# A change to a kernel

A Trainium2 kernel in raw Bass. Each change is traced through the code before it is run; then its result is given, and at the end why.

## The inputs

From the reference program:

~~~python
kernel_name = 'mk_recurrent_d2_jaxref_r8_7eb036'
~~~

The reference program's inputs, by name, type and shape:

~~~text
L0_attn_x: float32 [32, 256, 128]
L0_attn_Wq: float32 [128, 128]
L0_attn_Wk: float32 [128, 128]
L0_attn_Wv: float32 [128, 128]
L0_attn_Wo: float32 [128, 128]
L0_ffn_centroids: float32 [8, 128]
L0_ffn_ln_g: float32 [8, 128]
L0_ffn_ln_b: float32 [8, 128]
L0_ffn_W1: float32 [8, 128, 512]
L0_ffn_b1: float32 [8, 512]
L0_ffn_W2: float32 [8, 512, 128]
L0_ffn_b2: float32 [8, 128]
L1_attn_w_r: float32 [128, 128]
L1_attn_w_k: float32 [128, 128]
L1_attn_w_v: float32 [128, 128]
L1_attn_w_g: float32 [128, 128]
L1_attn_w_o: float32 [128, 128]
L1_attn_time_maa_k: float32 [128]
L1_attn_time_maa_v: float32 [128]
L1_attn_time_maa_r: float32 [128]
L1_attn_time_maa_g: float32 [128]
L1_attn_time_decay: float32 [16]
L1_attn_time_faaaa: float32 [16]
L1_attn_ln_g: float32 [128]
L1_attn_ln_b: float32 [128]
L1_ffn_gate_w: float32 [128, 8]
L1_ffn_gate_b: float32 [8]
L1_ffn_w1: float32 [8, 128, 512]
L1_ffn_b1: float32 [8, 512]
L1_ffn_w2: float32 [8, 512, 128]
L1_ffn_b2: float32 [8, 128]
~~~

## The kernel

This version passes the check below. Parts that the changes do not touch are left out, as marked.

~~~python
from collections import namedtuple
from contextlib import ExitStack
import concourse.bass as bass
from concourse import mybir
ALU = mybir.AluOpType
ACT = mybir.ActivationFunctionType
F32 = mybir.dt.float32
I32 = mybir.dt.int32
U32 = mybir.dt.uint32
AX = mybir.AxisListType
P = 128
B, L, D = 32, 256, 128
TOK = B * L
# ... lines 14 to 17 left out
E, F = 8, 512
FC = F // P
HEADS, HN = 16, 8
SLOT = 256
HALVES = SLOT // P
CHOICES = (1, 2)
WHOLE = tuple(TOK * c // SLOT - 1 for c in CHOICES)
SINGLES = E + 1
FIRST_SINGLE, PERIOD = 7, (4, 8)
TILES = tuple(n + SINGLES for n in WHOLE)
# ... lines 28 to 34 stand in the diff
YB = 4
PT, PAIRS = 2 * GT, G // 2
GOT_BEFORE = 16 * PAIRS // YB
# ... lines 38 to 41 left out
HUGE = 3.0e38
ENGINES = 5
WB = 4
# ... lines 45 to 51 stand in the diff
REGION = TOK + SLOT
REGION_BLOCKS = REGION // P
ROOT_AFTER = (None, None, None, 2, 6)
# ... lines 55 to 58 left out
C_B1 = (0, E * FC)
C_LNG = 2 * E * FC
# ... lines 61 to 65 left out
class Steps:
    def __init__(self, sem, per=0):
        self.sem, self.per, self.base, self.n = sem, per, 0, 0
    def at(self, i):
        assert self.n in (0, self.per), (self.n, self.per)
        self.base, self.n = i * self.per, 0
    def one(self):
        self.n += 1
        return 1
    def all(self):
        return self.base + self.n
# ... lines 77 to 86 stand in the diff
    return table[:, first:first + n * SINGLES].rearrange("p (a b) -> p a b", b=n)[:, :, n - 1]
def of_whole(table, numbers, la):
    n = PERIOD[la]
    first = FIRST_SINGLE + 1 - n
    pieces = [(table[:, 0:first], numbers[:, 0:first])] if first else []
    return pieces + [(table[:, first:first + n * SINGLES].rearrange("p (a b) -> p a b", b=n)[:, :, 0:n - 1],
                      numbers[:, first:first + (n - 1) * SINGLES].rearrange("p (a b) -> p a b", b=n - 1))]
def program(nc, a, out):
    with ExitStack() as ctx:
        def sb(name, shape, dt=F32):
            return ctx.enter_context(nc.sbuf_tensor(name, shape, dt))
        def sem(name):
            return ctx.enter_context(nc.semaphore(name))
        X = sb("X", [P, NT, D])
        XN_ROWS = sb("XN_ROWS", [P, NT, ROW])
        XN, TAG = XN_ROWS[:, :, 0:D], XN_ROWS[:, :, D:ROW]
        S = sb("S", [P, NT, D])
        XN2 = sb("XN2", [P, NT, D])
        KV = [XN2[:, par * NT // 2:(par + 1) * NT // 2, :].rearrange("p a b -> p (a b)") for par in range(2)]
        TOEP = sb("TOEP", [P, HEADS, 2 * P])
        COLS = sb("COLS", [P, P])
        IDENT = sb("IDENT", [P, P])
        UPPER = sb("UPPER", [P, P])
        ONES = sb("ONES", [P, P])
        BLOCK = sb("BLOCK", [P, D + HEADS])
        ZERO4 = sb("ZERO4", [P, 1])
# ... lines 113 to 119 stand in the diff
        TU = sb("TU", [P, HEADS])
        LW = sb("LW", [P, HEADS])
        WVM = sb("WVM", [P, HEADS])
        GB = sb("GB", [P, E])
        GWT = sb("GWT", [P, E])
        WA = sb("WA", [P, 4, D])
        WT = sb("WT", [P, 5, D])
        B2 = sb("B2", [P, E, D])
        MX = sb("MX", [P, 2, NT])
        IDX = sb("IDX", [P, NT])
        CNT = sb("CNT", [P, 5, E])
        TE = sb("TE", [P, MAXT], I32)
        TEF = sb("TEF", [P, MAXT])
        TR = sb("TR", [P, MAXT], I32)
# ... lines 134 to 136 left out
        WTS = sb("WTS", [P, 3, NT])
        ARENA = sb("ARENA", [P, WORDS])
        def carve(space=None, begin=0):
            space = ARENA if space is None else space
            at, words = [begin], space.shape[-1]
            def take(*shape):
                n = 1
                for s in shape:
                    n *= s
                v = space[:, at[0]:at[0] + n]
                at[0] += n
                assert at[0] <= words, at[0]
                if len(shape) == 2:
                    v = v.rearrange("p (a b) -> p a b", a=shape[0])
                if len(shape) == 3:
                    v = v.rearrange("p (a b c) -> p a b c", a=shape[0], b=shape[1])
                return v
            return take
# ... lines 155 to 161 stand in the diff
        passed = sem("passed")
        td_in = sem("td_in")
        cols_in = sem("cols_in")
        params_in = sem("params_in")
        wa_in = sem("wa_in")
        wv_meaned = sem("wv_meaned")
        b2_in = sem("b2_in")
        rows_zeroed = sem("rows_zeroed")
        consts_made = sem("consts_made")
        pool_steps = sem("pool_steps")
        cols_turned = sem("cols_turned")
        cols_kept = sem("cols_kept")
        zero_filled = [sem(f"zero_filled{i}") for i in range(2)]
        ranks_kept = sem("ranks_kept")
        slots_made = sem("slots_made")
        tiles_made = sem("tiles_made")
        singles_made = sem("singles_made")
        lw_made = sem("lw_made")
        exp_made = sem("exp_made")
        toep_cut = sem("toep_cut")
        x_in = [sem(f"x_in{i}") for i in range(4)]
        empty_made = sem("empty_made")
        expo_made = sem("expo_made")
        tails_filled = sem("tails_filled")
        counts_made = sem("counts_made")
        out_done = sem("out_done")
        def some(layer, names):
            names = names.split()
            return namedtuple("Sems", names)(*(sem(f"{n}_{layer}") for n in names))
# ... lines 191 to 193 left out
        D0 = some("d0", "sent0 sent1")
        E0 = some("e0", "scaled summed")
        table_steps = sem("table_steps")
# ... lines 197 to 204 stand in the diff
        CB = [some(la, "u_steps u_made silu_made post_steps x_made") for la in range(2)]
        AT = some("a0", "turned xt_made qkv_made ek_made eq_made v_made phi_steps phi_made "
                        "aug_made masked num_made out_steps out_made o_turned ot_kept s_made s_kept")
# ... lines 208 to 210 left out
        def rounds(eng, first, count, body, ways=2, turns=1):
            with eng.Fori(0, count // (ways * turns)) as it:
# ... lines 213 to 221 stand in the diff
        def arrive(sp):
            sp.sem_inc(phase_done, 1)
        def barrier(eng, n):
            eng.drain().then_inc(phase_done, 1)
            eng.wait_ge(phase_done, ENGINES * n)
        def row(arr, g, j):
            return arr[:, bass.ds(g * GT + j, 1), :].rearrange("p a d -> p (a d)")
        def grp(arr, g):
            return arr[:, bass.ds(g * GT, GT), :]
        t1 = carve(XN2[:].rearrange("p a d -> p (a d)"))
        EMPTY = t1(FILL * ROW)
        TAIL = t1(E, 2, ROW)
# ... lines 234 to 263 left out
        A_XT = [t3(GT, P) for _ in range(LEAD)]
# ... lines 265 to 267 left out
        A_KF = [t3(GT, D) for _ in range(2)]
        A_VA = [t3(GT, D + HEADS) for _ in range(2)]
        A_QF = [t3(GW) for _ in range(2)]
# ... lines 271 to 273 left out
        A_OT = t3(GW)
        A_ND = PS[:, 5:7, :].rearrange("p b (j c) -> p (b j) c", j=2)
# ... lines 276 to 284 stand in the diff
        F_Y = [t4(HALVES, D) for _ in range(2)]
        F_PAR = [t4(FC + 2) for _ in range(2)]
        F_B2 = [t4(D) for _ in range(2)]
        F_Z = [t4(HALVES, D) for _ in range(2)]
        F_U = [t4(HALVES, D) for _ in range(2)]
        t7 = carve()
        M_Y = [t7(PT, D) for _ in range(PAIRS)]
        M_T = [t7(PT, P) for _ in range(2)]
        M_ST = [t7(PT, 6) for _ in range(4)]
        M_SM = [t7(9, PT) for _ in range(4)]
        t5 = carve()
        C_Y = [t5(2 * GT, D) for _ in range(YB)]
        C_G = [t5(GT, D) for _ in range(2)]
# ... lines 298 to 314 left out
        def load_b2(sp, la):
            src = a[f"L{la}_ffn_b2"].rearrange("(o e) d -> o (e d)", o=1).to_broadcast([P, E * D])
            sp.dma_start(B2[:].rearrange("p e d -> p (e d)"), src).then_inc(b2_in, 16)
        def load_hidden(sp, la, e, q):
            w1 = a["L1_ffn_w1" if la else "L0_ffn_W1"]
            sp.dma_start(F_W1[q], w1.rearrange("e d f -> d e f")[:, bass.ds(e, 1), :]
                         .rearrange("p e f -> p (e f)")).then_inc(w_in[q], 16)
        def load_result(sp, la, e, q):
            w2 = a["L1_ffn_w2" if la else "L0_ffn_W2"]
# ... lines 324 to 330 stand in the diff
            def load(i, par, use):
                hold(sp, RW.turned, i + 1)
                sp.dma_start(R_XS[par], grp(XN, i)).then_inc((RW.xs_in0, RW.xs_in1)[par], 16)
            for i in range(2):
# ... lines 335 to 350 stand in the diff
                else:
                    hold(sp, f.xf_made, t + CREDIT - WB + 1)
                load_rows(sp, la, t, q)
                sp.wait_ge(f.h_made, t + CREDIT - WB + 1)
# ... lines 355 to 370 stand in the diff
                sp.wait_ge((f.y_out0, f.y_out1)[t % 2], stored(la, t))
        def sp_fetch_y(sp):
            def fetch(g):
# ... lines 374 to 376 left out
                for i in range(CHOICES[1]):
                    rows = ybuf[i * TOK:(i + 1) * TOK, :].rearrange("(i p j) d -> p i j d", p=P, j=PT)
                    sp.dma_start(C_Y[q][:, i * GT:(i + 1) * GT, :],
                                 rows[:, g // 2, g % 2 * GT:(g % 2 + 1) * GT, :]).then_inc(got[q], 16)
            def store(g):
# ... lines 382 to 399 left out
        def pool_dispatch(pool):
# ... lines 401 to 409 left out
            def cut_heads(heads):
                for h in heads:
                    pool.wait_ge(exp_made, h + 1)
                    d = TOEP[:, h, 0:P]
                    pool.affine_select(out=d, in_=d, compare_op=ALU.is_ge, fill=0.0, base=-1,
                                       pattern=[[1, P]], channel_multiplier=-1).then_inc(toep_cut, 1)
# ... lines 416 to 423 left out
        def pe_norm(pe):
            s = LNS
            def turn(i):
                pe.wait_ge(s.xn_made, i + 1)
                if i >= 2:
                    pe.wait_ge(s.xt_made, i - 1)
                for j in range(PT):
                    last = pe.transpose(PS[:, 2 * (i % 2) + j // GT, j % GT * P:(j % GT + 1) * P],
                                        XN[:, i * PT + j, :], IDENT[:])
                last.then_inc(s.xn_turned, 1)
# ... lines 434 to 452 left out
        def pe_linear_attention(pe):
            def turn(g):
                pe.wait_ge(N0.xn_made, g + 1)
                if g >= LEAD:
                    pe.wait_ge(N0.lg_kept, g)
                for j in range(GT):
                    last = pe.transpose(PS[:, TURN_BANKS[g], j * P:(j + 1) * P], XN[:, g * GT + j, :], IDENT[:])
                last.then_inc(AT.turned, 1)
            def ranks(p, bank):
                pe.wait_ge(N0.onehot_made, p + 1)
                at = PS[:, bank, P // 2:P]
# ... lines 464 to 522 left out
            def body(g):
                par = g % 2
                if g + 1 < G:
                    project(g + 1)
                if g == 0:
                    pe.wait_ge(N0.lg_kept, LEAD)
                sums(g, par)
                if g > 0:
                    turn_back(g - 1)
                if g + LEAD < G:
                    turn(g + LEAD)
                if g == G - 3:
                    totals()
                apply(g, par)
                if g > 0:
                    final(g - 1)
                if g + LEAD < G:
                    logits(g + LEAD)
# ... lines 541 to 555 left out
        def pe_experts(pe, la, last_turn=None, last_final=None):
            f, n = FF[la], TILES[la]
# ... lines 558 to 560 left out
            loads = LOADS_BEFORE[la]
            def turn(t, q, use):
                par = q % 2
                if la == 0:
                    pe.wait_ge(E0.scaled, t + 1)
                else:
# ... lines 567 to 573 stand in the diff
                par = q % 2
# ... lines 575 to 581 stand in the diff
                last.then_inc(f.h_made, 1)
            def result(t, q, use):
# ... lines 584 to 600 stand in the diff
            turn(1, 1, 0)
            if la:
                pe.wait_ge(RW.s_kept, CREDIT + G - 1)
            hidden(0, 0, 0)
            if la:
                last_turn()
                turn(2, 2, 0)
# ... lines 608 to 617 stand in the diff
            def turn(g, par, use):
                pe.wait_ge(xs_in[par], 16 * (use + 1))
                pe.wait_ge(RW.xt_made, g)
                if not (isinstance(g, int) and g < 2):
                    pe.wait_ge(RW.g_kept, g - 1)
                for j in range(GT):
                    last = pe.transpose(PS[:, 0, j * P:(j + 1) * P], R_XS[par][:, j, :], IDENT[:])
                last.then_inc(RW.turned, 1)
            def project_kvr(g, first=False):
# ... lines 627 to 629 left out
                if not first:
# ... lines 631 to 640 left out
            def project_g(g):
                pe.wait_ge(RW.xt_made, g + 2 if not isinstance(g, int) or g + 2 <= G else G)
# ... lines 643 to 668 left out
            def turn_back(g):
                pe.wait_ge(RW.yn_made, g + 1)
                pe.wait_ge(RW.yg_made, g)
                pe.wait_ge(RW.k_kept, g + 3 if not isinstance(g, int) or g + 3 <= G else G)
                pe.wait_ge(RW.kv_added, g + 3 if not isinstance(g, int) or g + 3 <= G else G)
# ... lines 674 to 676 left out
            def final(g):
                pe.wait_ge(RW.yg_made, g + 1)
                pe.wait_ge(RW.v_kept, g + 4 if not isinstance(g, int) or g + 4 <= G else G)
# ... lines 680 to 683 left out
            def body(g, par, use, has=(1, 1, 1, 1)):
                chunk(g, par, 0)
                if not has[1]:
                    pe.wait_ge(ranks_kept, 1)
                chunk(g, par, 1)
                if has[2]:
                    project_kvr(g + 1, not has[0])
                chunk(g, par, 2)
                if has[0]:
                    final(g - 2)
                if has[3]:
                    turn(g + 2, par, use + 1)
                chunk(g, par, 3)
                if has[2]:
                    project_g(g + 1)
                if has[1]:
                    turn_back(g - 1)
# ... lines 701 to 714 left out
        def act_merge(act):
# ... lines 716 to 719 left out
            def apply(i):
                act.wait_ge(s.rs_made, i + 1)
                for j in range(PT):
                    last = nc.scalar.activation(XN[:, i * PT + j, :], X[:, i * PT + j, :], ACT.Identity,
                                                scale=M_SM[i % 4][:, 7, j:j + 1], bias=M_SM[i % 4][:, 8, j:j + 1])
# ... lines 725 to 740 left out
        def act_linear_attention(act):
# ... lines 742 to 782 left out
            def decays(heads):
                act.wait_ge(lw_made, 2)
                act.wait_ge(expo_made, 1)
                for h in heads:
                    nc.scalar.activation(TOEP[:, h, :], EXPO, ACT.Exp, scale=LW[:, h:h + 1]).then_inc(exp_made, 1)
            def body(g):
                if g + 1 < G:
                    exps(g + 1, (g + 1) % 2)
                if g > 0:
                    keep_out(g - 1)
                if g + LEAD < G:
                    keep_turned(g + LEAD)
                if g > 0:
                    keep_s(g - 1)
                if g + LEAD + 1 < G:
                    normalize(g + LEAD + 1)
                if g + LEAD < G:
                    keep_logits(g + LEAD)
                for b in range(3, len(BATCHES)):
                    if g == ROOT_AFTER[b]:
                        root(b)
                if 2 <= g < 10:
                    decays(range(2 * (g - 2), 2 * (g - 1)))
# ... lines 806 to 824 left out
            for g in range(G):
                body(g)
            keep_out(G - 1)
            keep_s(G - 1)
        def act_experts(act, la, func, last_affine=None, last_keep=None):
            f = FF[la]
            act.sem_inc(f.hid_made, CREDIT)
# ... lines 832 to 843 stand in the diff
                for c in range(FC):
                    last = nc.scalar.activation(
                        F_H[par][:, c, 0:n], PS[:, 2 + 2 * par + c // 2, (c % 2) * SLOT:(c % 2) * SLOT + n],
                        func, bias=F_PAR[par][:, c:c + 1])
# ... lines 848 to 875 stand in the diff
                act.wait_ge(got[q], GOT_BEFORE + 16 * CHOICES[1] * (use + 1))
                act.wait_ge(b.u_made, g + CREDIT - 1)
                for j in range(GT):
                    last = nc.scalar.activation(PS[:, q % 2, j * D:(j + 1) * D], C_Y[q][:, j, :], ACT.Identity,
                                                scale=WTS[:, 0, bass.ds(g * GT + j, 1)])
                last.then_inc(w0_made, 1)
            def silu(g, par):
                act.wait_ge(b.u_made, g + CREDIT + 1)
                act.wait_ge(b.post_steps, g + CREDIT - 1)
                nc.scalar.activation(PS[:, C_SILU + par, :], PS[:, C_TOTAL + par, :], ACT.Silu).then_inc(b.silu_made, 1)
            def body(g, q, use):
                first_choice(g, q, use)
                silu(g - 1, (q - 1) % 2)
# ... lines 889 to 897 left out
        def act_recurrence(act):
# ... lines 899 to 940 left out
            def body(g, par, use, has=(1, 1, 1, 1)):
                if has[1]:
                    squares(g - 1, 1 - par)
                if has[2]:
                    keep_kvr(g + 1, 1 - par)
                if has[1]:
                    roots(g - 1)
                if has[0]:
                    keep_s(g - 2)
                if has[3]:
                    keep_turned(g + 2, par)
                if has[1]:
                    affine(g - 1)
                if has[2]:
                    gates(g + 1, 1 - par, not has[1])
# ... lines 956 to 965 left out
        def variance_stages(v, s, k, st, sm):
            def sums():
                v.wait_ge(s.ln_steps, k.all())
                v.tensor_tensor(sm[:, 0, :], st[:, :, 1], st[:, :, 4], ALU.add).then_inc(s.ln_steps, k.one())
                v.tensor_tensor(sm[:, 1, :], st[:, :, 1], st[:, :, 4], ALU.subtract)
                v.tensor_tensor(sm[:, 2, :], st[:, :, 2], st[:, :, 5], ALU.add).then_inc(s.ln_steps, k.one())
            def squares():
                v.wait_ge(s.ln_steps, k.all())
                v.scalar_tensor_tensor(out=sm[:, 3, :], in0=sm[:, 1, :], scalar=D / 4.0, in1=sm[:, 1, :],
                                       op0=ALU.mult, op1=ALU.mult).then_inc(s.ln_steps, k.one())
                v.tensor_scalar(sm[:, 0, :], sm[:, 0, :], 0.5, None, ALU.mult).then_inc(s.ln_steps, k.one())
            def both():
                v.wait_ge(s.ln_steps, k.all())
                v.tensor_tensor(sm[:, 4, :], sm[:, 2, :], sm[:, 3, :], ALU.add).then_inc(s.ln_steps, k.one())
# ... lines 980 to 984 left out
        def dve_norm(v):
# ... lines 986 to 992 left out
            def variances(b):
# ... lines 994 to 1001 left out
                v.tensor_tensor(sm[2], st[:, :, 2], st[:, :, 5], ALU.add).then_inc(s.ln_steps, k.one())
                v.wait_ge(s.ln_steps, k.all())
                v.scalar_tensor_tensor(out=sm[3], in0=sm[1], scalar=D / 4.0, in1=sm[1], op0=ALU.mult, op1=ALU.mult)
                v.tensor_scalar(sm[MEAN], sm[0], 0.5, None, ALU.mult).then_inc(s.ln_steps, k.one())
                v.wait_ge(s.ln_steps, k.all())
                v.tensor_tensor(sm[4], sm[2], sm[3], ALU.add).then_inc(s.ln_steps, k.one())
                v.wait_ge(s.ln_steps, k.all())
                v.tensor_scalar(sm[1], sm[4], LN_EPS / D, LN_EPS * LN_EPS, ALU.mult, ALU.add)
                v.tensor_scalar(sm[VAR], sm[4], 1.0 / D, LN_EPS, ALU.mult, ALU.add).then_inc(s.rt_steps, kr.one())
# ... lines 1011 to 1013 left out
            def scales(b):
# ... lines 1015 to 1017 left out
                v.reciprocal(N_SM[:, RS:RS + 2, tiles], N_SM[:, SD:SD + 2, tiles]).then_inc(s.rt_steps, kr.one())
# ... lines 1019 to 1023 left out
            def step(ins):
                ins.then_inc(s.rt_steps, kr.one())
                v.wait_ge(s.rt_steps, kr.all())
            def choose(p):
                tiles = slice(p * PT, (p + 1) * PT)
                lg, eq, code = D_LG[:, tiles, :], D_EQ[:, tiles, :], D_CODE[:, tiles, :]
                best, first = MX[:, 0, tiles], IDX[:, tiles]
# ... lines 1031 to 1089 left out
        def dve_merge(v, choose):
# ... lines 1091 to 1098 left out
            def moments(i):
# ... lines 1100 to 1103 left out
                last.then_inc(s.ln_steps, k.one())
# ... lines 1105 to 1114 left out
            def logits(i):
                v.wait_ge(s.logits_made, i + 1)
                v.tensor_tensor(pair(LG, i), PS[:, 4 + i % 2, 0:PT * E].rearrange("p (t e) -> p t e", e=E),
                                GB[:].unsqueeze(1).to_broadcast([P, PT, E]), ALU.add).then_inc(s.lg_kept, 1)
# ... lines 1119 to 1135 left out
        def dve_route(v):
            c, r = CHOICES[1], RT
            k = Steps(r.rt_steps)
            def step(ins):
                ins.then_inc(r.rt_steps, k.one())
                v.wait_ge(r.rt_steps, k.all())
            def choose(first, n):
# ... lines 1143 to 1145 left out
                for i in range(c):
                    at = IDX if i else TAG[:, :, 1]
# ... lines 1148 to 1212 left out
        def dve_linear_attention(v):
            kp, ko = Steps(AT.phi_steps, 2), Steps(AT.out_steps, 2)
            stats, variances, scales, choose, count, slots, begins, tiles = dve_norm(v)
            def phi(g, par):
# ... lines 1217 to 1219 left out
                v.tensor_scalar(A_E, A_E, 1.0, None, ALU.min).then_inc(AT.phi_steps, kp.one())
                v.wait_ge(AT.eq_made, g + 1)
                v.tensor_scalar(A_E2, A_E2, 1.0, None, ALU.min).then_inc(AT.phi_steps, kp.one())
# ... lines 1223 to 1234 left out
            def divide(g):
                ko.at(g)
                v.wait_ge(AT.num_made, g + 1)
                v.tensor_scalar(A_DD, A_DEN, DEN_EPS, None, ALU.add).then_inc(AT.out_steps, ko.one())
                v.wait_ge(AT.out_steps, ko.all())
                v.reciprocal(A_DD, A_DD).then_inc(AT.out_steps, ko.one())
# ... lines 1241 to 1245 left out
            def body(g):
                for b in range(3, len(BATCHES)):
                    if g == ROOT_AFTER[b] + 1:
                        scales(b)
                mask(g)
                if g + 1 < G:
                    phi(g + 1, (g + 1) % 2)
                if g % 2 == 0:
                    if g < G - 2:
                        slots(g // 2)
                else:
                    if g < G - 3:
                        count((g + 1) // 2)
                    if g == G - 3:
                        slots(PAIRS - 1)
                if g == G - 1:
                    begins()
                divide(g)
                if g == G - 1:
                    tiles()
                if g % 2 == 0 and g // 2 + 1 < PAIRS:
                    choose(g // 2 + 1)
                    if g == G - 4:
                        count(PAIRS - 1)
                for i in STATS_IN.get(g, ()):
                    last = stats(i)
                    if i + 1 == BATCHES[batch_of(i)][1]:
                        last.then_inc(N0.ln_steps, 1)
                        variances(batch_of(i))
                if 8 <= g < 12:
                    for h in range(4 * (g - 8), 4 * (g - 7)):
                        v.wait_ge(toep_cut, h + 1)
                        v.scalar_tensor_tensor(out=TOEP[:, h, 0:P], in0=IDENT[:], scalar=TU[:, h:h + 1],
                                               in1=TOEP[:, h, 0:P], op0=ALU.mult, op1=ALU.add)
# ... lines 1280 to 1304 left out
        def dve_experts(v, la, last_normalize=None, last_gate=None):
# ... lines 1306 to 1308 left out
            def table(ins):
                ins.then_inc(table_steps, ks.one())
                v.wait_ge(table_steps, ks.all())
            def ends():
                base = 2.0 * WHOLE[la]
# ... lines 1314 to 1344 left out
            def singles():
                tef = of_singles(TEF, la)
                v.tensor_reduce(H_PART[:, 0, 0:SINGLES], H_PAST, AX.X, ALU.add)
                table(v.tensor_scalar(tef, H_TE, float(E - 1), None, ALU.min))
                v.tensor_copy(of_singles(TE, la), tef)
                table(v.scalar_tensor_tensor(out=H_PART[:, 1, 0:SINGLES], in0=ITILE[:, 0:SINGLES], scalar=2.0 * WHOLE[la],
                                             in1=H_PART[:, 0, 0:SINGLES], op0=ALU.add, op1=ALU.add))
                v.tensor_copy(of_singles(TR, la), H_PART[:, 1, 0:SINGLES]).then_inc(singles_made, 1)
            kd = Steps(f.dst_steps, 3 if la else 1)
            v.sem_inc(f.xf_made, CREDIT)
            v.sem_inc(f.y_kept, CREDIT)
            if la == 0:
                v.sem_inc(E0.summed, CREDIT)
# ... lines 1358 to 1387 stand in the diff
                    v.tensor_copy(F_PAR[par][:, FC + 1:FC + 2], COLS[:, bass.ds(e + C_LNB, 1)])
                v.tensor_copy(F_PAR[par][:, 0:FC], COLS[:, bass.ds(e * FC + C_B1[la], FC)]
                              ).then_inc(f.par_made, 1)
                destinations(t, q, use)
# ... lines 1392 to 1398 stand in the diff
                                    ALU.mult, ALU.add).then_inc(f.xf_made, 1)
                else:
                    v.tensor_copy(xf, ps).then_inc(f.xf_made, 1)
# ... lines 1402 to 1412 stand in the diff
                    return
                hold(v, f.y_kept, t + 1)
                v.tensor_copy(F_B2[par], b2.rearrange("p e d -> p (e d)")).then_inc(f.b2_made, 1)
            def result(t, q, use):
                par = q % 2
# ... lines 1418 to 1426 stand in the diff
                    return
# ... lines 1428 to 1436 stand in the diff
                if t == 2:
                    past()
                if t == 3:
                    singles()
            if la:
                hold(v, tiles_made, 1)
                chosen = [inputs(0, 0, 0)]
                last_normalize()
                chosen.append(inputs(1, 1, 0))
                last_gate()
            else:
# ... lines 1448 to 1456 stand in the diff
            v.sem_inc(b.post_steps, CREDIT)
            def total(g, q):
                par = q % 2
                v.wait_ge(w0_made, g + 1)
                v.wait_ge(b.silu_made, g - 1 if not isinstance(g, int) else max(g - 1, 0))
                for j in range(GT):
                    y = slice(j * D, (j + 1) * D)
                    last = v.scalar_tensor_tensor(out=PS[:, C_TOTAL + par, y], in0=C_Y[q][:, GT + j, :],
                                                  scalar=WTS[:, 1, bass.ds(g * GT + j, 1)], in1=PS[:, par, y],
# ... lines 1466 to 1473 left out
            def body(g, q, use):
                total(g, q)
                gated(g - 1, (q - 1) % 2)
# ... lines 1477 to 1488 left out
        def dve_recurrence(v, route):
# ... lines 1490 to 1541 left out
            def inverses(g):
                kc.at(g)
                v.wait_ge(RW.sd_made, g + 1)
                v.wait_ge(RW.r_kept, g + 3 if not isinstance(g, int) or g + 3 <= G else G)
                v.reciprocal(PS[:, 3, 0:64], R_SM[:, 2, :]).then_inc(RW.gn_steps, kc.one())
            def normalize(g, par):
                v.wait_ge(RW.gn_steps, kc.all())
                v.tensor_tensor(R_YN.rearrange("p t (h m) -> p h t m", m=HN),
                                R_Y[par].rearrange("p (h t m) -> p h t m", t=GT, m=HN),
                                PS[:, 3, 0:64].rearrange("p (h t) -> p h t", t=GT).unsqueeze(3)
                                .to_broadcast([P, HEADS, GT, HN]), ALU.mult).then_inc(RW.yn_made, 1)
            def last_normalize():
# ... lines 1554 to 1557 left out
                v.tensor_tensor(R_YN.rearrange("p t (h m) -> p h t m", m=HN),
                                R_Y[(G - 1) % 2].rearrange("p (h t m) -> p h t m", t=GT, m=HN),
                                inv.rearrange("p (h t) -> p h t", t=GT).unsqueeze(3)
                                .to_broadcast([P, HEADS, GT, HN]), ALU.mult).then_inc(RW.yn_made, 1)
# ... lines 1562 to 1570 left out
            def body(g, par, use, has=(1, 1, 1, 1)):
                before, other = has[1], 1 - par
                if has[2]:
                    mixes(g + 1, other)
                products(g, par, 0)
                total(g, par, 0)
                products(g, par, 1)
                if before:
                    sum_squares(g - 1)
                total(g, par, 1)
                products(g, par, 2)
                if has[2]:
                    last_products(g + 1, other)
                if before:
                    inverses(g - 1)
                total(g, par, 2)
                if before:
                    normalize(g - 1, other)
                products(g, par, 3)
                total(g, par, 3)
                if before:
                    gate(g - 1, other)
                if has[3]:
                    differences(g + 2, par)
                if isinstance(g, int) and g == 1:
                    route.tiles()
# ... lines 1597 to 1610 left out
        def _(sp):
            row = lambda n: a[n].rearrange("(o d) -> o d", o=1)
            sp.dma_start(TD[:], row("L1_attn_time_decay").to_broadcast([P, HEADS])).then_inc(td_in, 16)
# ... lines 1614 to 1634 left out
            sp.dma_start(GB[:], row("L1_ffn_gate_b").to_broadcast([P, E])).then_inc(params_in, 16)
            sp.dma_start(TU[:], row("L1_attn_time_faaaa").to_broadcast([P, HEADS])).then_inc(params_in, 16)
# ... lines 1637 to 1684 left out
        def _(pool):
            k = Steps(pool_steps)
            def made(ins):
                ins.then_inc(pool_steps, k.one())
                pool.wait_ge(pool_steps, k.all())
            made(pool.memset(TAIL, 0.0))
            made(pool.memset(ONES[:], 1.0))
            made(pool.affine_select(out=IDENT[:], in_=ONES[:], compare_op=ALU.is_equal, fill=0.0, base=0,
                                    pattern=[[1, P]], channel_multiplier=-1))
            made(pool.affine_select(out=UPPER[:], in_=ONES[:], compare_op=ALU.is_gt, fill=0.0, base=0,
                                    pattern=[[1, P]], channel_multiplier=-1))
            bv = BLOCK[:, 0:D].rearrange("p (h n) -> p h n", n=HN)
            ov = ONES[:].rearrange("p (h n) -> p h n", n=HN)
            made(pool.affine_select(out=bv, in_=ov, compare_op=ALU.is_ge, fill=0.0, base=0,
                                    pattern=[[-HN, HEADS], [0, HN]], channel_multiplier=1))
            made(pool.affine_select(out=bv, in_=bv, compare_op=ALU.is_ge, fill=0.0, base=HN - 1,
                                    pattern=[[HN, HEADS], [0, HN]], channel_multiplier=-1))
            made(pool.affine_select(out=BLOCK[:, D:D + HEADS], in_=ONES[:, 0:HEADS], compare_op=ALU.is_ge, fill=0.0,
                                    base=0, pattern=[[-HN, HEADS]], channel_multiplier=1))
            made(pool.affine_select(out=BLOCK[:, D:D + HEADS], in_=BLOCK[:, D:D + HEADS], compare_op=ALU.is_ge,
                                    fill=0.0, base=HN - 1, pattern=[[HN, HEADS]], channel_multiplier=-1))
# ... lines 1706 to 1712 stand in the diff
            made(pool.iota(TAG[:, :, 0].rearrange("p (i j) -> p i j", j=PT), [[P * PT, PAIRS], [1, PT]], base=0,
                           channel_multiplier=PT, allow_small_or_imprecise_dtypes=True))
            for i, eps in enumerate((LN_EPS, DEN_EPS, GN_EPS)):
                made(pool.memset(EPSC[:, i:i + 1], eps))
            pool.memset(ZERO4[:], 0.0).then_inc(consts_made, 1)
            made(pool.iota(TAIL[:, :, :, D], [[SLOT, E], [1, 2]], base=NO_TOKEN + P * FILL, channel_multiplier=2,
                           allow_small_or_imprecise_dtypes=True))
            pool.wait_ge(rows_zeroed, 2)
            pool.iota(EMPTY.rearrange("p (r w) -> p r w", w=ROW)[:, :, D], [[1, FILL]], base=NO_TOKEN,
                      channel_multiplier=FILL, allow_small_or_imprecise_dtypes=True).then_inc(empty_made, 1)
            made(pool.iota(EXPO, [[1, 2 * P]], base=-1, channel_multiplier=-1,
                           allow_small_or_imprecise_dtypes=True))
            pool.affine_select(out=EXPO, in_=EXPO, compare_op=ALU.is_ge, fill=0.0, base=-1,
                               pattern=[[1, 2 * P]], channel_multiplier=-1).then_inc(expo_made, 1)
# ... lines 1727 to 1730 left out
            def kv_products(g, par):
# ... lines 1732 to 1734 left out
                for c in range(3):
# ... lines 1736 to 1738 left out
                    pool.tensor_tensor(
                        KV[par].rearrange("p (a m n) -> p a m n", n=HN, m=HN)[:, of_heads, :, :],
                        k.unsqueeze(2).to_broadcast([P, HEADS, HN, HN]),
                        vals.unsqueeze(3).to_broadcast([P, HEADS, HN, HN]), ALU.mult).then_inc(RW.kv_made, 1)
# ... lines 1743 to 1762 left out
        def _(pe):
# ... lines 1764 to 1773 left out
        def _(act):
# ... lines 1775 to 1784 left out
        def _(v):
# ... lines 1786 to 1822 left out
~~~

## The check

Each version is built for the chip and then run in the instruction-level simulator with its race detector on. The run must end, and the outputs must be finite and agree with the reference within bounds. A version can fail by a data race, a semaphore race, a deadlock, NaN or inf, wrong values, a read of memory that it has not written, or a refusal by the build. The simulator fills memory that was never written with NaN and refuses most reads of bytes that still belong to an earlier tile.

## Change 1, to the kernel above

~~~diff
--- before.py
+++ after.py
@@ -28,7 +28,7 @@
 MAXT = max(TILES)
 THR = TOK // SLOT
 ROW = D + 2
-NO_TOKEN = 2 * TOK + SINGLES * P
+NO_TOKEN = 2 * TOK + 2 * SINGLES * P
 FILL = 16
 FILL_ROWS = -(-(2 * WHOLE[1] + SINGLES + E) // FILL) * FILL * P
 FILLS = FILL_ROWS // (P * FILL)
@@ -45,7 +45,7 @@
 COL_PARAMS = 16 * 11
 PARAMS = 16 * 8
 WA_PARAMS = 16 * 4
-LOADS_BEFORE = ((0,) * WB, tuple((TILES[0] + WB - 1 - q) // WB for q in range(WB)))
+LOADS_BEFORE = ((0,) * 2 * WB, tuple((TILES[0] + WB - 1 - q) // WB for q in range(WB)) * 2)
 CREDIT = 2
 LEAD = 4
 BATCHES = ((0, 1), (1, 3), (3, 8), (8, 12), (12, 16))
@@ -77,10 +77,20 @@
 def single(la, t):
     n = t - FIRST_SINGLE
     return n // PERIOD[la] if n >= 0 and n % PERIOD[la] == 0 else None
-def blocks(la, t):
-    return HALVES if single(la, t) is None else 1
+def blocks(la, t, q):
+    if isinstance(t, int):
+        return HALVES if single(la, t) is None else 1
+    return 1 if q == PERIOD[la] - 1 else HALVES
 def stored(la, t):
-    return 16 * sum(blocks(la, u) for u in range(t % 2, t + 1, 2))
+    return 16 * sum(blocks(la, u, u % PERIOD[la]) for u in range(t % 2, t + 1, 2))
+def stored_at(la, t, q, use, back):
+    if isinstance(t, int):
+        return stored(la, t - back)
+    like, n = q + 2 * PERIOD[la], PERIOD[la]
+    each = (stored(la, like + n - back) - stored(la, like - back)) * WB // n
+    return use * each + stored(la, like - back) - like // WB * each
+def near(la, t, q, use, by):
+    return t + by, (q + by) % PERIOD[la], use + (q % WB + by) // WB
 def of_singles(table, la):
     n = PERIOD[la]
     first = FIRST_SINGLE + 1 - n
@@ -113,7 +123,7 @@
         EPSC = sb("EPSC", [P, 3])
         IE8 = sb("IE8", [P, E])
         ITHR = sb("ITHR", [P, 2, THR])
-        NO_ROW = sb("NO_ROW", [P, SINGLES])
+        NO_ROW = sb("NO_ROW", [P, 2 * SINGLES])
         ITILE = sb("ITILE", [P, MAXT])
         DST = sb("DST", [P, WB, HALVES], U32)
         TD = sb("TD", [P, HEADS])
@@ -155,7 +165,7 @@
         PS = ctx.enter_context(nc.psum_tensor("PS", [P, 8, 512], F32))
         disp = [nc.dram_tensor("disp0", (E * REGION + P * FILL, ROW), F32, kind="Internal").ap(),
                 nc.dram_tensor("disp1", (FILL_ROWS, ROW), F32, kind="Internal").ap()]
-        ybuf = nc.dram_tensor("ybuf", (3 * TOK + SINGLES * P + P * FILL, D), F32, kind="Internal").ap()
+        ybuf = nc.dram_tensor("ybuf", (3 * TOK + 2 * SINGLES * P + P * FILL, D), F32, kind="Internal").ap()
         x_dram = a["L0_attn_x"].rearrange("b (h p) d -> p (b h) d", p=P)
         out_dram = out.rearrange("b (h p) d -> p (b h) d", p=P)
         phase_done = sem("phase_done")
@@ -197,8 +207,8 @@
         w0_made = sem("w0_made")
         RT = some(1, "rt_steps onehot_made ranks_made w_exp")
         SC = some(1, "sent0 sent1")
-        w_in = [sem(f"w_in{q}") for q in range(WB)]
-        rows_in = [sem(f"rows_in{q}") for q in range(WB)]
+        w_in = [sem(f"w_in{q}") for q in range(WB)] * 2
+        rows_in = [sem(f"rows_in{q}") for q in range(WB)] * 2
         got = [sem(f"got{q}") for q in range(YB)]
         FF = [some(la, "turned xf_made h_made "
                        "hid_made y_made dst_steps b2_made par_made y_kept y_out0 y_out1") for la in range(2)]
@@ -213,9 +223,16 @@
                 for u in range(ways * turns):
                     q = (first + u) % ways
                     body(it * (ways * turns) + (first + u), q, it * turns + (first + u) // ways)
-        def each_tile(first, end, body):
-            for t in range(first, end):
-                body(t, t % WB, t // WB)
+        def tile_rounds(eng, la, first, end, body):
+            n, start, stop = PERIOD[la], first, TILES[la] - 2
+            while start < WB + 2 or (stop - start) % n:
+                body(start, start % n, start // WB)
+                start += 1
+            with eng.Fori(0, (stop - start) // n) as it:
+                for u in range(start, start + n):
+                    body(it * n + u, u % n, it * (n // WB) + u // WB)
+            for t in range(stop, end):
+                body(t, t % n, t // WB)
         def hold(eng, s, value):
             eng.wait_ge(s, value)
             eng.sem_inc(passed, 1)
@@ -276,9 +293,9 @@
         A_NUM, A_DEN = A_ND[:, :, 0:D], A_ND[:, :, D:D + HEADS]
         t4 = carve()
         t8 = carve(KV[0])
-        F_W1 = [t8(F) for _ in range(WB)]
-        F_W2 = [t8(FC, D) for _ in range(WB)]
-        F_D = [t4(HALVES, ROW) for _ in range(WB)]
+        F_W1 = [t8(F) for _ in range(WB)] * 2
+        F_W2 = [t8(FC, D) for _ in range(WB)] * 2
+        F_D = [t4(HALVES, ROW) for _ in range(WB)] * 2
         F_C = [t4(HALVES) for _ in range(2)]
         F_X = [t4(SLOT) for _ in range(2)]
         F_H = [t4(FC, SLOT) for _ in range(2)]
@@ -324,7 +341,7 @@
             sp.dma_start(F_W2[q], w2.rearrange("e (c p) d -> p (e c) d", p=P)
                          [:, bass.ds(e * FC, FC), :]).then_inc(w_in[q], 16)
         def first_weights(sp, la, t):
-            e = sp.value_load(TE[0:1, t:t + 1], min_val=0, max_val=E - 1)
+            e = sp.value_load(TE[0:1, bass.ds(t, 1)], min_val=0, max_val=E - 1)
             load_hidden(sp, la, e, t)
             load_result(sp, la, e, t)
         def sp_recurrence(sp):
@@ -335,16 +352,16 @@
                 load(i, i, 0)
             rounds(sp, 2, G - 2, load)
         def load_rows(sp, la, t, q):
-            n = blocks(la, t)
-            at = sp.value_load(TR[0:1, t:t + 1], min_val=0, max_val=disp[la].shape[0] // P - n)
+            n = blocks(la, t, q)
+            at = sp.value_load(TR[0:1, bass.ds(t, 1)], min_val=0, max_val=disp[la].shape[0] // P - n)
             sp.dma_start(F_D[q][:, 0:n, :], disp[la].rearrange("(t p) d -> p t d", p=P)
                          [:, bass.ds(at, n), :]).then_inc(rows_in[q], 16)
         def sp_experts(sp, la):
             f = FF[la]
             def load(t, q, use):
-                if t == FIRST_SINGLE:
+                if isinstance(t, int) and t == FIRST_SINGLE:
                     hold(sp, singles_made, la + 1)
-                e = sp.value_load(TE[0:1, t:t + 1], min_val=0, max_val=E - 1)
+                e = sp.value_load(TE[0:1, bass.ds(t, 1)], min_val=0, max_val=E - 1)
                 if la == 0:
                     hold(sp, E0.scaled, t - WB + 1)
                     hold(sp, f.b2_made, t - WB + 1)
@@ -355,16 +372,16 @@
                 load_hidden(sp, la, e, q)
                 sp.wait_ge(f.y_made, t + CREDIT - WB + 1)
                 load_result(sp, la, e, q)
-            each_tile(WB, TILES[la], load)
+            tile_rounds(sp, la, WB, TILES[la], load)
         def pool_store_y(pool, la):
             f = FF[la]
             def store(t, q, use):
                 hold(pool, f.y_kept, t + CREDIT + 1)
-                for h in range(blocks(la, t)):
+                for h in range(blocks(la, t, q)):
                     pool.indirect_dma_start(
-                        out=ybuf, out_offset=bass.IndirectOffsetOnAxis(ap=DST[:, q, h:h + 1], axis=0),
+                        out=ybuf, out_offset=bass.IndirectOffsetOnAxis(ap=DST[:, q % WB, h:h + 1], axis=0),
                         in_=F_Y[q % 2][:, h, :], in_offset=None).then_inc((f.y_out0, f.y_out1)[q % 2], 16)
-            each_tile(0, TILES[la], store)
+            tile_rounds(pool, la, 0, TILES[la], store)
         def all_stored(sp, la):
             f = FF[la]
             for t in (TILES[la] - 2, TILES[la] - 1):
@@ -567,7 +584,7 @@
                     pe.wait_ge(rows_in[q], 16 * (loads[q] + use + 1))
                 pe.wait_ge(f.xf_made, t + 1)
                 rows = F_D[q][:, :, 0:D] if la else F_Z[par]
-                for h in range(blocks(la, t)):
+                for h in range(blocks(la, t, q)):
                     last = pe.transpose(PS[:, par, h * P:(h + 1) * P], rows[:, h, :], IDENT[:])
                 last.then_inc(f.turned, 1)
             def hidden(t, q, use):
@@ -575,7 +592,7 @@
                 pe.wait_ge(w_in[q], 32 * (loads[q] + use + 1))
                 pe.wait_ge(f.xf_made, t + CREDIT + 1)
                 pe.wait_ge(f.hid_made, t + 1)
-                n = blocks(la, t) * P
+                n = blocks(la, t, q) * P
                 for c in range(FC):
                     last = pe.matmul(PS[:, 2 + 2 * par + c // 2, (c % 2) * SLOT:(c % 2) * SLOT + n],
                                      F_W1[q][:, c * P:(c + 1) * P], F_X[par][:, 0:n], start=True, stop=True)
@@ -584,17 +601,17 @@
                 par = q % 2
                 pe.wait_ge(f.hid_made, t + CREDIT + 1)
                 pe.wait_ge(f.y_kept if la else E0.summed, t + 1)
-                if la and t == 1:
+                if la and isinstance(t, int) and t == 1:
                     pe.wait_ge(RW.s_kept, CREDIT + G)
-                for h in range(blocks(la, t)):
+                for h in range(blocks(la, t, q)):
                     for c in range(FC):
                         last = pe.matmul(PS[:, 6 + par, h * D:(h + 1) * D], F_H[par][:, c, h * P:(h + 1) * P],
                                          F_W2[q][:, c, :], start=(c == 0), stop=(c == FC - 1))
                 last.then_inc(f.y_made, 1)
             def body(t, q, use):
-                turn(t + 1, (q + 1) % WB, use + (q + 1) // WB)
+                turn(*near(la, t, q, use, 1))
                 hidden(t, q, use)
-                result(t - 1, (q - 1) % WB, use + (q - 1) // WB)
+                result(*near(la, t, q, use, -1))
             if la:
                 pe.wait_ge(RW.g_kept, G)
             turn(0, 0, 0)
@@ -608,10 +625,10 @@
                 hidden(1, 1, 0)
                 last_final()
                 result(0, 0, 0)
-            each_tile(1 + la, n - 1, body)
-            hidden(n - 1, (n - 1) % WB, (n - 1) // WB)
+            tile_rounds(pe, la, 1 + la, n - 1, body)
+            hidden(n - 1, (n - 1) % PERIOD[la], (n - 1) // WB)
             for t in (n - 2, n - 1):
-                result(t, t % WB, t // WB)
+                result(t, t % PERIOD[la], t // WB)
         def pe_recurrence(pe):
             xs_in = (RW.xs_in0, RW.xs_in1)
             pe.sem_inc(RW.turned, CREDIT)
@@ -832,12 +849,12 @@
             def scale(t, q, use):
                 act.wait_ge(rows_in[q], 16 * (use + 1))
                 act.wait_ge(f.turned, t + 1)
-                for h in range(blocks(la, t)):
+                for h in range(blocks(la, t, q)):
                     last = nc.scalar.activation(F_Z[q % 2][:, h, :], F_D[q][:, h, 0:D], ACT.Identity,
                                                 scale=F_D[q][:, h, D + 1:D + 2])
                 last.then_inc(E0.scaled, 1)
             def hidden(t, q):
-                par, n = q % 2, blocks(la, t) * P
+                par, n = q % 2, blocks(la, t, q) * P
                 act.wait_ge(f.h_made, t + CREDIT + 1)
                 act.wait_ge(f.par_made, t + 1)
                 act.wait_ge(f.y_made, t + 1)
@@ -848,28 +865,28 @@
                 last.then_inc(f.hid_made, 1)
             def silu(t, q):
                 act.wait_ge(E0.summed, t + CREDIT + 1)
-                y = F_Y[q % 2][:, 0:blocks(la, t), :]
+                y = F_Y[q % 2][:, 0:blocks(la, t, q), :]
                 nc.scalar.activation(y, y, ACT.Silu).then_inc(f.y_kept, 1)
             def both(t, q, use):
-                scale(t + 2, (q + 2) % WB, use + (q + 2) // WB)
+                scale(*near(la, t, q, use, 2))
                 hidden(t, q)
-                silu(t - 1, (q - 1) % WB)
+                silu(*near(la, t, q, use, -1)[0:2])
             if la:
                 hidden(0, 0)
                 last_affine()
                 hidden(1, 1)
                 last_keep()
-                each_tile(2, TILES[la], lambda t, q, use: hidden(t, q))
+                tile_rounds(act, la, 2, TILES[la], lambda t, q, use: hidden(t, q))
                 return
             n = TILES[0]
             for t in range(3):
                 scale(t, t, 0)
             hidden(0, 0)
-            each_tile(1, n - 2, both)
+            tile_rounds(act, la, 1, n - 2, both)
             for t in (n - 2, n - 1):
-                hidden(t, t % WB)
-                silu(t - 1, (t - 1) % WB)
-            silu(n - 1, (n - 1) % WB)
+                hidden(t, t % PERIOD[la])
+                silu(t - 1, (t - 1) % PERIOD[la])
+            silu(n - 1, (n - 1) % PERIOD[la])
         def act_combine(act):
             b = CB[1]
             def first_choice(g, q, use):
@@ -1358,30 +1375,30 @@
             def destinations(t, q, use):
                 kd.at(t)
                 v.wait_ge(rows_in[q], 16 * (LOADS_BEFORE[la][q] + use + 1))
-                if t >= WB:
-                    v.wait_ge((f.y_out0, f.y_out1)[q % 2], stored(la, t - WB))
-                m = blocks(la, t)
+                if not (isinstance(t, int) and t < WB):
+                    v.wait_ge((f.y_out0, f.y_out1)[q % 2], stored_at(la, t, q, use, WB))
+                m = blocks(la, t, q)
                 number, first = F_D[q][:, 0:m, D], F_D[q][:, 0:m, D + 1]
                 if la == 0:
-                    v.tensor_copy(DST[:, q, 0:m], number).then_inc(f.dst_steps, kd.one())
+                    v.tensor_copy(DST[:, q % WB, 0:m], number).then_inc(f.dst_steps, kd.one())
                     return
                 c = F_C[q % 2][:, 0:m]
-                v.tensor_tensor(c, first, TEF[:, t:t + 1].to_broadcast([P, m]), ALU.not_equal
+                v.tensor_tensor(c, first, TEF[:, bass.ds(t, 1)].to_broadcast([P, m]), ALU.not_equal
                                 ).then_inc(f.dst_steps, kd.one())
                 v.wait_ge(f.dst_steps, kd.all())
                 v.scalar_tensor_tensor(out=c, in0=c, scalar=float(TOK), in1=number, op0=ALU.mult, op1=ALU.add
                                        ).then_inc(f.dst_steps, kd.one())
                 v.wait_ge(f.dst_steps, kd.all())
                 if m == HALVES:
-                    v.tensor_copy(DST[:, q, :], c).then_inc(f.dst_steps, kd.one())
+                    v.tensor_copy(DST[:, q % WB, :], c).then_inc(f.dst_steps, kd.one())
                     return
-                v.tensor_tensor(DST[:, q, 0:m], c, NO_ROW[:, single(la, t):single(la, t) + 1], ALU.min
+                v.tensor_tensor(DST[:, q % WB, 0:m], c, NO_ROW[:, bass.ds(use, 1)], ALU.min
                                 ).then_inc(f.dst_steps, kd.one())
             def inputs(t, q, use):
                 par = q % 2
-                if t == FIRST_SINGLE:
+                if isinstance(t, int) and t == FIRST_SINGLE:
                     hold(v, singles_made, la + 1)
-                e = v.value_load(TE[0:1, t:t + 1], min_val=0, max_val=E - 1)
+                e = v.value_load(TE[0:1, bass.ds(t, 1)], min_val=0, max_val=E - 1)
                 hold(v, f.hid_made, t + 1)
                 if la == 0:
                     v.tensor_copy(F_PAR[par][:, FC:FC + 1], COLS[:, bass.ds(e + C_LNG, 1)])
@@ -1392,7 +1409,7 @@
                 v.wait_ge(f.turned, t + CREDIT + 1)
                 v.wait_ge(f.h_made, t + 1)
                 v.wait_ge(f.par_made, t + 1)
-                n = blocks(la, t) * P
+                n = blocks(la, t, q) * P
                 ps, xf = PS[:, par, 0:n], F_X[par][:, 0:n]
                 if la == 0:
                     v.tensor_scalar(xf, ps, F_PAR[par][:, FC:FC + 1], F_PAR[par][:, FC + 1:FC + 2],
@@ -1402,11 +1419,11 @@
                 return e
             def out_bias(e, t, q):
                 par = q % 2
-                if t == 0:
+                if isinstance(t, int) and t == 0:
                     v.wait_ge(b2_in, 16 * (la + 1))
                 b2 = B2[:, bass.ds(e, 1), :]
                 if la == 0:
-                    m = blocks(la, t)
+                    m = blocks(la, t, q)
                     hold(v, E0.summed, t + 1)
                     v.tensor_tensor(F_U[par][:, 0:m, :], F_D[q][:, 0:m, 0:D], b2.to_broadcast([P, m, D]), ALU.add
                                     ).then_inc(f.b2_made, 1)
@@ -1418,9 +1435,9 @@
                 v.wait_ge(f.y_made, t + CREDIT + 1)
                 v.wait_ge(f.b2_made, t + 1)
                 v.wait_ge(f.dst_steps, kd.per * (t + 1))
-                if t >= 2:
-                    v.wait_ge((f.y_out0, f.y_out1)[par], stored(la, t - 2))
-                m = blocks(la, t)
+                if not (isinstance(t, int) and t < 2):
+                    v.wait_ge((f.y_out0, f.y_out1)[par], stored_at(la, t, q, use, 2))
+                m = blocks(la, t, q)
                 ps, y = PS[:, 6 + par, 0:m * D].rearrange("p (h d) -> p h d", d=D), F_Y[par][:, 0:m, :]
                 if la == 0:
                     v.tensor_tensor(y, ps, F_U[par][:, 0:m, :], ALU.add).then_inc(E0.summed, 1)
@@ -1428,9 +1445,11 @@
                 v.tensor_tensor(y, ps, F_B2[par].unsqueeze(1).to_broadcast([P, m, D]), ALU.add
                                 ).then_inc(f.y_kept, 1)
             def body(t, q, use):
-                e = inputs(t + 1, (q + 1) % WB, use + (q + 1) // WB)
-                result(t - 1, (q - 1) % WB, use + (q - 1) // WB)
-                out_bias(e, t + 1, (q + 1) % WB)
+                e = inputs(*near(la, t, q, use, 1))
+                result(*near(la, t, q, use, -1))
+                out_bias(e, *near(la, t, q, use, 1)[0:2])
+                if not isinstance(t, int):
+                    return
                 if t == 1:
                     ends()
                     rows_of()
@@ -1448,9 +1467,9 @@
                 chosen = [inputs(t, t, 0) for t in range(2)]
             for t in range(2):
                 out_bias(chosen[t], t, t)
-            each_tile(1, n - 1, body)
+            tile_rounds(v, la, 1, n - 1, body)
             for t in (n - 2, n - 1):
-                result(t, t % WB, t // WB)
+                result(t, t % PERIOD[la], t // WB)
         def dve_combine(v):
             b = CB[1]
             v.sem_inc(b.u_made, CREDIT)
@@ -1706,7 +1725,7 @@
             made(pool.iota(IE8[:], [[1, E]], base=E, channel_multiplier=0, allow_small_or_imprecise_dtypes=True))
             made(pool.iota(ITHR[:], [[P, 2], [SLOT, THR]], base=0, channel_multiplier=0,
                            allow_small_or_imprecise_dtypes=True))
-            made(pool.iota(NO_ROW[:], [[P, SINGLES]], base=2 * TOK, channel_multiplier=1,
+            made(pool.iota(NO_ROW[:], [[P, 2 * SINGLES]], base=2 * TOK, channel_multiplier=1,
                            allow_small_or_imprecise_dtypes=True))
             made(pool.iota(ITILE[:], [[1, MAXT]], base=0, channel_multiplier=0,
                            allow_small_or_imprecise_dtypes=True))
~~~

### Trace

1. The diff, in order.
 - `NO_TOKEN`, `NO_ROW`, `ybuf` and the `NO_ROW` iota: spare rows double, from 9·128 to 18·128.
 - `LOADS_BEFORE`, `w_in`, `rows_in`, `F_W1`, `F_W2`, `F_D`: lists repeated twice, so an index q up to 7 names the slot q % 4.
 - `blocks`: gains q, which `stored` now passes to it. `stored_at`, `near`: new arithmetic for register tile numbers.
 - `each_tile` becomes `tile_rounds`: a Python prologue, a `Fori`, and a Python tail.
 - `value_load` of `TE`/`TR` and the slice of `TEF` go through `bass.ds(t, 1)`.
 - SP `load`, Pool `store`, PE `turn/hidden/result`, ACT `scale/hidden/silu` and DVE `destinations/inputs/out_bias/result/body`: the new q, and `isinstance(t, int)` put before tests of t.

2. Constants: `WHOLE` is (31, 63), `TILES` is (40, 72), `PERIOD` is (4, 8). Single tiles of layer 0 are 7, 11, ..., 39; those of layer 1 are 7, 15, ..., 71.

3. `tile_rounds`, layer 0: stop = 38. From first = 4, the prologue runs 4 and 5; at 6, `start < WB + 2` is false and (38 - 6) % 4 = 0. The loop has 8 trips with u = 6..9, q = 2, 3, 0, 1, and covers 6..37; the tail is 38, 39. Layer 1: stop = 70, start = 6, 64 / 8 = 8 trips, q = 6, 7, 0..5, use = 2·it + 1, 1, 2, 2, 2, 2, 3, 3. The last loop tile is 69 with use 17 = 69 // 4. The tiles are all covered once.

4. Does `blocks` agree for registers? q == PERIOD - 1 means t = 7 mod 4 or mod 8, and every register t, `near` -1 included, is at least 5, so tile 3 is never meant. It agrees.

5. `near`: q = 7, by = 1 gives q 0 and use + (3 + 1) // 4 = use + 1. q = 4, by = -1 gives q 3 and use - 1; t = 12, use 3 becomes t = 11, use 2. Correct.

6. `stored_at`, layer 0, back 4, q = 3: like = 11, stored(7) = 112, stored(11) = 160, each = 48. At t = 7, use = 1: 48 + 112 - 96 = 64, and stored(3) = 64. At t = 11, use = 2: 112, and stored(7) = 112. Layer 1, q = 7: like = 23, stored(19) = 288, each = 112·4 // 8 = 56, and 56 + 288 - 5·56 = 64 at t = 7. Back 2, layer 0, q = 2: 64 + 160 - 128 = 96 = stored(4). The counts hold.

7. Is `NO_ROW[:, bass.ds(use, 1)]` in range? use at singles is 1, 3, ..., 17, and the width is 18. The largest row is 16384 + 2304 - 1 = 18687, below `NO_TOKEN` = 18688. The largest empty destination is 18688 + 2047 + 8192 = 28927; `ybuf` has 24576 + 2304 + 2048 = 28928 rows. In range by one.

8. `Steps.at(t)` with a register: layer 1 makes three increments for full and single tiles alike, layer 0 makes one, so the assert holds and `kd.all()` is base plus n.

9. `if not isinstance(t, int): return` in the DVE body: `ends`, `past` and `singles` belong to t = 1, 2, 3, all in the prologue 1..5. They are still emitted.

10. `if isinstance(t, int) and t == FIRST_SINGLE: hold(sp, singles_made, la + 1)`: is tile 7 ever a Python integer on SP? By step 3 the prologue has only 4 and 5, and tile 7 is it·4 + 7 in the loop. The test is false there, and the tail has 38 and 39. So SP emits no wait on `singles_made` here. The same happens on DVE, where `inputs` for 7 comes from body t = 6, in the loop.

11. DVE side. `singles()` copies to `of_singles(TE, la)`, then `table(...)` issues a later DVE operation and waits for it. The Trainium skill's PSUM page gives VectorE a strict FIFO queue, and that wait follows the copy on the same queue; `TEF` is under a `table` wait itself. DVE's own reads are covered by this.

12. SP side. `TE[0, 7]` and `TR[0, 7]` are written by `singles()`, at the end of DVE body t = 3. Does another wait on SP imply it? `e = sp.value_load(TE[0:1, bass.ds(t, 1)], ...)` comes ahead of the other waits of `load(7)`, so the latest ones before it are those of `load(6)`: `E0.scaled` at 3, `b2_made` at 3, `h_made` at 5, `y_made` at 6 + 2 - 4 + 1 = 5.

13. With the two credits, `y_made` 5 means PE `result(2)`. It lies in PE body(3), after `turn(4)` and `hidden(3)`. `hidden(3)` needs `xf_made` 6, the xf of tile 3, made in DVE body(2). `result(2)` needs `hid_made` 5 (ACT hidden 2) and `E0.summed` 3 (tile 0). None needs DVE body(3) to have reached `singles()`. In DVE body(3), `inputs(4)` is followed by `result(2)`, which itself waits for `y_made` 5, then `out_bias(4)`, then `singles()`.

14. So the same `y_made` increment releases SP towards the read and DVE towards the operations before the write. For the `TR` read, `load(7)` adds only `E0.scaled` 4 and `b2_made` 4; `b2_made` 4 is `out_bias(3)` at the end of body(2), again before `singles()`. Nothing orders SP's reads of `TE[0, 7]` and `TR[0, 7]` with DVE's copies.

15. Could left-out code of SP wait earlier on `singles_made`? A wait before `load(4)` would stop: `singles()` follows `inputs(4)`, which needs tile 4's rows. Between `load(4)` and `load(7)` the SP lines are all printed. In layer 1 the same wait is lost; `hold(f.xf_made, t + CREDIT - WB + 1)` again names only earlier tiles, and the value_load precedes it.

16. Consequence: SP probably reads first, so the index may also be unwritten bytes, unless a left-out line fills `TE[0, 7]`; an out-of-range tile number would be a second way to fail.

17. Forecast: slots, counts and bounds close in steps 3 to 9. The lost `singles_made` wait leaves SP's `value_load` of `TE` and `TR` at tile 7 unordered with DVE's `tensor_copy` on every schedule. That is expected as a data race, with a read of unwritten words as the next candidate.

Verdict before the run: it fails with a data race (chance of passing: 5 in 100).

### Result

The version read memory that it had not written, or went out of bounds.

~~~text
RuntimeError: Attempt to read data for sbuf tensor TE (id: 35) accessed memory that's uninitialized
~~~

## Trying a fix

Step 10 found it: the `FIRST_SINGLE` tests never fire inside `Fori`, so SP can read `TE` at tile 7 before `singles()` writes it, hence uninitialized `TE`. Both holds must move to tile `WB + 1`, which stays a Python integer and follows the tile 4 inputs that `singles()` needs.

~~~diff
--- before.py
+++ after.py
@@ -360,5 +360,5 @@
             f = FF[la]
             def load(t, q, use):
-                if isinstance(t, int) and t == FIRST_SINGLE:
+                if isinstance(t, int) and t == WB + 1:
                     hold(sp, singles_made, la + 1)
                 e = sp.value_load(TE[0:1, bass.ds(t, 1)], min_val=0, max_val=E - 1)
@@ -1397,5 +1397,5 @@
             def inputs(t, q, use):
                 par = q % 2
-                if isinstance(t, int) and t == FIRST_SINGLE:
+                if isinstance(t, int) and t == WB + 1:
                     hold(v, singles_made, la + 1)
                 e = v.value_load(TE[0:1, bass.ds(t, 1)], min_val=0, max_val=E - 1)
~~~

Both layers emit `load(5)` and `inputs(5)` before their loops, so the waits precede every single tile's read. DVE reaches `singles()` in body(3), using rows and weights only through tile 4, so holding `load(5)` closes no cycle. No count or space total changes. The remaining risk is a second fault that the early stop hid, in the register-valued waits, the `ybuf` rows or the `Fori` lowering. Chance of passing: 73 in 100.

The patched version passed the check.

The run confirms that waits at tile `WB + 1` close the fault and shows no second one; the patched version was not run on a chip. The SP wait adds more order than needed: loads 5 and 6, of full tiles, now wait for `singles()` too. "Both holds must move" is too strong: a `tile_rounds` prologue that reaches tile 7 would keep the old place. The DVE hold, already covered by step 11, was not tested alone. "No count or space total changes" is too wide: each `hold` also does `eng.sem_inc(passed, 1)`, so against change 1 the patch raises `passed` four more times, once on SP and once on DVE in each layer.

## Why change 1 failed

The deciding rule, from the Trainium skill's architecture page, is that engines synchronise only through semaphores. In the passing kernel `each_tile` gave every t as a Python integer, so `t == FIRST_SINGLE` put the wait on `singles_made` before SP's first read of a single tile's index. Without it a chip could take a stale expert or row index (not run).

The trace in hindsight. Steps 10 to 14 reached the cause; the error is the ranking in step 17, "expected as a data race, with a read of unwritten words as the next candidate", which put second what step 16 had called likely. After `y_made` 5, SP has one DMA issue before the `value_load`, while DVE has `result(2)`, `out_bias(4)`, a `tensor_reduce` and a `tensor_scalar` followed by a wait on `table_steps`. The read likely comes first, when the column holds nothing, and the check's text lists a read of memory that the version has not written among the failures.

Step 15 is right that layer 1 loses the same wait, but the outcome there differs: column 7 of `TE` was written by layer 0's `singles()` and `of_whole` for period 8 skips it, so there SP could read an old value, a race rather than unwritten memory (not run).

The numbers of steps 3, 6, 7 and 13 recount correctly, and the patched version passed with that arithmetic unchanged.

To carry over. When an unrolled loop becomes a register loop, check every test on the loop number that emits a wait, and find where that number still is a Python integer. If the unwaited reader has less left to do than the writer, and nothing wrote those bytes earlier, forecast an unwritten read before a race.
